# A change to a kernel

A Trainium2 kernel in raw Bass for eight cores. Each change is traced through the code before it is run; then its result is given, and at the end why.

## The inputs

From the reference program:

~~~python
kernel_name = 'mk_seq_preln_d1_jaxref_1024_a62dc0'
~~~

The reference program's inputs, by name, type and shape, before any split over the cores:

~~~text
L0_attn_x: float32 [8, 2048, 1024]
L0_attn_W_charge: float32 [1, 1024]
L0_attn_b_charge: float32 [1]
L0_attn_W_shell: float32 [64, 1024]
L0_attn_b_shell: float32 [64]
L0_attn_omega: float32 [32, 64]
L0_attn_rff_bias: float32 [32]
L0_attn_W_combine: float32 [64, 320]
L0_attn_W_v: float32 [1024, 1024]
L0_attn_b_v: float32 [1024]
L0_attn_W_out: float32 [1024, 1024]
L0_attn_b_out: float32 [1024]
L0_attn_log_temp: float32 []
L0_ffn_gate_w: float32 [16, 1024]
L0_ffn_expert_bias: float32 [16]
L0_ffn_w1: float32 [16, 512, 1024]
L0_ffn_b1: float32 [16, 512]
L0_ffn_w2: float32 [16, 1024, 512]
L0_ffn_b2: float32 [16, 1024]
L0_ffn_w3: float32 [16, 512, 1024]
L0_ffn_b3: float32 [16, 512]
L0_ffn_sw1: float32 [1024, 1024]
L0_ffn_sb1: float32 [1024]
L0_ffn_sw2: float32 [1024, 1024]
L0_ffn_sb2: float32 [1024]
L0_ffn_sw3: float32 [1024, 1024]
L0_ffn_sb3: float32 [1024]
~~~

## The kernel

This version passes the check below. Parts that the changes do not touch are left out, as marked.

~~~python
import math
import numpy as np
import ml_dtypes
import concourse.bass as bass
import concourse.mybir as mybir
from concourse.bass_utils import run_bass_kernel_spmd
F32 = mybir.dt.float32
BF16 = mybir.dt.bfloat16
AF = mybir.ActivationFunctionType
ALU = mybir.AluOpType
AX = mybir.AxisListType
I32 = mybir.dt.int32
N = 2048
D = 1024
NTT = 16
NDC = 8
DFF = 512
NE = 16
FDFF = 1024
RFF_SCALE = math.sqrt(2.0 / 64.0) * math.sqrt(math.exp(-0.5))
MAGS = [math.sqrt(abs((-1.0) ** m / math.factorial(m)) + 1e-10) for m in range(5)]
TWO_PI = 2.0 * math.pi
C1 = 6.28125
C2 = TWO_PI - C1
PI_LO = float(np.nextafter(np.float32(np.pi), np.float32(0.0)))
DECAY = 0.03
BIGC = 12582912.0
CONSTVALS = [1e-5, 1.0, math.pi / 2, -0.5, -1.0, 0.5, 0.0, 0.1, BIGC, -BIGC, 0.0, 0.0]
SMALL = [("sq", 1024), ("gate", 128), ("om", 128), ("wc", 192), ("bv", 8)]
BIASES = [("sq", 1), ("rff", 1), ("lt", 1), ("ebias", 16), ("b1", 64), ("b3", 64), ("sb1", 8), ("sb3", 8)]
NSMALL, NBIAS = sum(n for _, n in SMALL), sum(n for _, n in BIASES)
def column_of(table):
    at, out = 0, {}
    for nm, n in table:
        out[nm] = slice(at, at + n)
        at += n
    return out
SMALL_AT, BIAS_AT = column_of(SMALL), column_of(BIASES)
WEIGHT_SHAPES = {
# ... lines 40 to 45 left out
SB = 320
TB = 256
NOV = (2 * N - 1) // TB
NBLK = NE + NOV
NTILE = 3 * NE + 2 * NOV
NSLOT = NTILE * 128
OVER = NE * 384
PRECAST = (1, 3, 5, 7)
UNUSED = 4.0 * N
ROUTE_ROW = [
# ... lines 56 to 65 left out
    def __init__(self, sem, known):
        self.sem = sem
        self.known = known
        self.at = {}
        self.n = 0
    def tick(self, *name):
        self.n += 1
        self.at[name] = self.n
        return self.sem, 1
    def of(self, *name):
        return self.sem, self.known.get(name, 1)
    def last(self):
        return self.sem, max(self.n, 1)
def program(known):
    nc = bass.Bass("TRN2", target_bir_lowering=False)
    x_in = nc.dram_tensor("x_in", [N, D], F32, kind="ExternalInput").ap()
    out = nc.dram_tensor("out", [N, D], F32, kind="ExternalOutput").ap()
    W = {k: nc.dram_tensor(k, shp, F32, kind="ExternalInput").ap() for k, shp in WEIGHT_SHAPES.items()}
    w13_bf = nc.dram_tensor("w13_bf", [max(1, len(PRECAST)), 128, 8192], BF16, kind="Internal").ap()
    w2_bf = nc.dram_tensor("w2_bf", [max(1, len(PRECAST)), 128, 4096], BF16, kind="Internal").ap()
    hs_dr = nc.dram_tensor("hs_dr", [2, 128, 8192], BF16, kind="Internal").ap()
    sw13_bf = nc.dram_tensor("sw13_bf", [2, 128, 8192], BF16, kind="Internal").ap()
    ln2_dr = nc.dram_tensor("ln2_dr", [N, D], BF16, kind="Internal").ap()
    y_dr = nc.dram_tensor("y_dr", [2 * N, D], F32, kind="Internal").ap()
# ... lines 90 to 92 left out
    cv = np.tile(np.array(CONSTVALS, np.float32)[None, :], (128, 1))
# ... lines 94 to 99 left out
    route_np = np.concatenate([np.tile(row[None, :], (128, 1)), p_], axis=1)
# ... lines 101 to 103 left out
    A = nc.alloc_sbuf_tensor
# ... lines 105 to 108 left out
    hbuf = A("hbuf", [128, 8192], BF16)
    scr8 = A("scr8", [128, 2048], F32)
    pPT = A("pPT", [128, 2048], BF16)
    stage = [A("stage0", [128, 1024], BF16), A("stage1", [128, 1024], BF16)]
# ... lines 113 to 115 left out
    idf = A("idf", [128, 128], F32)
# ... lines 117 to 133 left out
    gatew = scr8[:, 512:768]
# ... lines 135 to 148 left out
    NR = sum(len(v) for _, v in ROUTE_ROW)
# ... lines 150 to 158 left out
    sidx = keepi[:, k0 + 110:k0 + 110 + NTILE]
    flag_f = rtmp[:, 0:NTILE]
    widx = keepi[:, k0 + 188:k0 + 188 + NOV]
    bo1 = keepf[:, k0 + 204:k0 + 264]
    bo3 = keepf[:, k0 + 264:k0 + 324]
    onehot = keepf[0:16, k0 + 324:k0 + 324 + NOV]
    token_f = keepf[:, k0 + 340:k0 + 340 + NTILE]
    at_place = [warena[:, 16384 + i * 1024: 17408 + i * 1024] for i in range(2)]
    at_tile = [warena[:, 18432:19680], pPT[:, 0:1248]]
    b1nat = s1a[0:16, 0:512]
    b3nat = s1c[0:16, 0:512]
    b2bf = pPT[0:16, 1024:2048]
    xg = [(stage[0][:, :], stage[1][:, :], pPT[:, 0:1024]), (pPT[:, 1024:2048], hbuf[:, 3840:4864])]
    xT = [hbuf[:, 0:2560], fmB[:, 12288:14336]]
    hT = [hbuf[:, 2560:3840], fmB[:, 14336:15360]]
    bsil = [s1a[:, 0:SB], s1c[:, 0:SB], hbuf[:, 4864:5504].bitcast(F32), hbuf[:, 5504:6144].bitcast(F32)]
    W13 = [warena[:, 8192:16384], fmA[:, 0:8192]]
    W2 = [warena[:, 16384:20480], fmA[:, 8192:12288]]
    W13o, W2o = fmB[:, 0:8192], fmB[:, 8192:12288]
    SW2 = warena[:, 8192:16384]
    SHARED_AT = (8192, 0)
    ybuf = [warena[:, i * 2048:(i + 1) * 2048].bitcast(F32) for i in range(4)]
    yall = fmA[:, :].bitcast(F32)
    ssil = [hbuf[:, 4096:5120].bitcast(F32), hbuf[:, 5120:6144].bitcast(F32)]
    gatewT = scr8[:, 1024:2048].bitcast(BF16)
# ... lines 184 to 186 left out
    P = nc.alloc_psum_tensor
    psA = P("psA", [128, 512], F32)
    psB = P("psB", [128, 512], F32)
    psG = P("psG", [128, 512], F32)
    psH = P("psH", [128, 512], F32)
    psC = P("psC", [128, 512], F32)
    psD = P("psD", [128, 512], F32)
    psE_f = P("psE", [128, 512], F32)
    psE, psG_b = psE_f[:, :].bitcast(BF16), psG[:, :].bitcast(BF16)
    psF = P("psF", [128, 512], F32)
    pe = Done(nc.alloc_semaphore("pe_done"), known.get("pe", {}))
    act = Done(nc.alloc_semaphore("act_done"), known.get("act", {}))
    dve = Done(nc.alloc_semaphore("dve_done"), known.get("dve", {}))
    pool = Done(nc.alloc_semaphore("pool_done"), known.get("pool", {}))
    sem = {}
    def landed(name):
        if name not in sem:
            sem[name] = nc.alloc_semaphore("landed_" + name)
        return sem[name]
    def lnT(dc, c0, c1):
        return fmA[:, dc * N + c0: dc * N + c1]
    def hbanks(k):
        return (psA, psB) if k == 0 else (psD, psH)
    def block_tokens(b):
        return SB if b % 2 == 0 else TB
    def block_rows(b):
        return (128, 128, 64) if b % 2 == 0 else (128, 128)
    def block_tile(b, i):
        return 3 * (b // 2) + i if b % 2 == 0 else 3 * NE + 2 * (b // 2) + i
    def hidden_bank(b, fc, w):
        return (psA, psB, psG)[(8 * b + 2 * fc + w) % 3]
    out_turn = {}
# ... lines 219 to 221 left out
    out_key = list(out_turn)
    def block_weights(b):
        x = b // 2
        return (W13[x % 2], W2[x % 2]) if b % 2 == 0 else (W13o, W2o)
    def weights_landed(kind, b):
        x = b // 2
        if b % 2:
            return landed(kind + "_over"), 16 * (x + 1)
        if x in PRECAST:
            return landed(f"{kind}_fetched"), 16 * (PRECAST.index(x) + 1)
        return landed(f"{kind}_cast{x % 2}"), 16 * (len([y for y in range(x % 2, x, 2) if y not in PRECAST]) + 1)
    def ybanks(ts):
        return (psC, psD) if ts % 2 == 0 else (psF, psH)
    wv_nat, wo_t = warena[:, 0:8192], warena[:, 8192:16384]
# ... lines 236 to 247 left out
    def tp(k, c):
        at = 4096 + c % 2 * 1536 + k * 512
        return hbuf[:, at:at + 512]
    def wvo(dc):
        return fmB[:, 12288 + dc * 1024: 13312 + dc * 1024] if dc < 4 else warena[:, 12288 + dc * 1024: 13312 + dc * 1024]
    def vpp(kt):
        return fmB[:, kt * 1024:(kt + 1) * 1024] if kt < 12 else warena[:, kt * 1024 - 8192: kt * 1024 - 7168]
    def probsT(c, kt):
        at = (14336, 0, 8192, 0 if kt < 8 else 12288)[c] + kt * 512
        return warena[:, at:at + 512]
# ... lines 258 to 260 left out
    def ln_stage(ln, tt):
        return stage[tt % 2][:, :] if ln == 1 else ln2_ring[tt % 7]
    def ln1_bank(tt):
        return psE if tt % 2 == 0 else psG_b
# ... lines 265 to 269 left out
    def pair(*key):
        return (psC, psD) if pair_turn[key] % 2 == 0 else (psF, psH)
    def pair_freed(*key):
        kind, i = pair_key[pair_turn[key] - 2]
        return act.of("wvev1", i) if kind == "w" else dve.of("beff1") if kind == "b" else \
            act.of("vev1", i) if kind == "v" else dve.of("x1b", i)
    def rows_beside(tt):
        c, r = divmod(tt, 4)
        tiles = (r, 4 + r) if c == 0 else (8 + r,) if c == 1 else (12 + r,) if c == 2 else ()
        return [(qi, b) for qi in tiles for b in range(qi // 4 + 1)]
    def keys_beside(tt):
        c, r = divmod(tt, 4)
        return [(c - 1, c * r + i) for i in range(c)]
# ... lines 283 to 297 left out
    def score_bank(*key):
        return (psA, psB)[score_turn[key] % 2]
    def score_freed(*key):
        n = score_turn[key] - 2
        if n < 0:
            return dve.of("t2", 4 + n)
        kind, a, b = score_key[n]
        return dve.of("rmx", a, b) if kind == "r" else act.of("exp", a, b) if kind == "t" else act.of("mxe", a)
    def den_bank(qi):
        return psG if qi < 4 or qi % 2 == 0 else psB
    def den_freed(qi):
        return dve.of("gev", gates_after(qi - 3)[-1]) if qi >= 4 and gates_after(qi - 3) else             dve.of("rden", qi - 1 if qi <= 4 else qi - 2)
    def gates_after(qi):
        return [tt - 1 for tt in turned_after(qi) if tt >= 1]
    def turned_after(qi):
        return [qi - 3] if 3 <= qi < 8 else [5, 6] if qi == 8 else [qi - 2] if qi > 8 else []
    def gpsimd_program(e):
        e.wait_ge(*dve.of("ones"))
        e.affine_select(idbf[:, :], ones1[:, :], [[1, 128]], ALU.is_equal, 0.0,
                        channel_multiplier=-1).then_inc(*pool.tick("idbf"))
        e.dma_start(out=bout_row, in_=W["L0_attn_b_out"][None, :]).then_inc(landed("bo"), 16)
        for g in range(8):
# ... lines 320 to 324 left out
        def pieces(ap):
            return ap.rearrange("p (a b) -> p a b", b=2048)
        def expert_hidden(x):
            return W["w13"][x * 128:(x + 1) * 128, :]
        def expert_output(x):
            return W["w2"][x * 128:(x + 1) * 128, :]
        def cast_hidden(x):
            e.dma_start(out=pieces(W13[x % 2]), in_=pieces(expert_hidden(x))).then_inc(landed(f"w13_cast{x % 2}"), 16)
        def cast_output(x):
            e.dma_start(out=pieces(W2[x % 2]), in_=pieces(expert_output(x))).then_inc(landed(f"w2_cast{x % 2}"), 16)
        def cast_shared(half):
            at = SHARED_AT[half]
            e.dma_start(out=pieces(warena[:, at:at + 8192]), in_=pieces(W["sw13"][half])
                        ).then_inc(landed(f"sw13_{half}"), 16)
        for i, x in enumerate(PRECAST):
            e.dma_start(out=pieces(w13_bf[i]), in_=pieces(expert_hidden(x))).then_inc(landed(f"cw13_{x}"), 16)
# ... lines 341 to 346 left out
        assert NE * 128 == N
        def gather_x(b):
            for i, n in enumerate(block_rows(b)):
                c = block_tile(b, i)
                e.indirect_dma_start(out=xg[b % 2][i][0:n, :], out_offset=None, in_=ln2_dr,
                                     in_offset=bass.IndirectOffsetOnAxis(ap=gidx[0:n, c:c + 1], axis=0),
                                     bounds_check=lim_x, oob_is_err=False).then_inc(landed(f"xg{b % 2}"), 16)
        def gather_hidden(j):
            e.indirect_dma_start(out=W13o, out_offset=None, in_=W["w13"],
                                 in_offset=bass.IndirectOffsetOnAxis(ap=widx[:, j:j + 1], axis=0),
                                 bounds_check=lim_x, oob_is_err=False).then_inc(landed("w13_over"), 16)
        def gather_output(j):
            e.indirect_dma_start(out=W2o, out_offset=None, in_=W["w2"],
                                 in_offset=bass.IndirectOffsetOnAxis(ap=widx[:, j:j + 1], axis=0),
                                 bounds_check=lim_x, oob_is_err=False).then_inc(landed("w2_over"), 16)
        def scatter_y(b, i):
            n, c, r = block_rows(b)[i], block_tile(b, i), out_turn[b, i] % 4
            e.wait_ge(*dve.of("yev", b, i))
            e.indirect_dma_start(out=y_dr,
                                 out_offset=bass.IndirectOffsetOnAxis(ap=sidx[0:n, c:c + 1], axis=0),
                                 in_=ybuf[r][0:n, :], in_offset=None,
                                 bounds_check=lim_y, oob_is_err=False).then_inc(landed(f"ysc{r}"), 16)
        e.wait_ge(*pe.of("sh3", 0, 3, 3))
        cast_hidden(0)
        e.wait_ge(*pe.of("places", 3))
        cast_output(0)
        for i in range(7):
            e.wait_ge(landed(f"ln2s{i}"), LN2_STORES[i])
        e.wait_ge(*dve.of("gidx"))
        gather_x(0)
        e.wait_ge(*dve.of("shm", 31))
        e.memset(xg[1][1], 0.0).then_inc(*pool.tick("xz1", 1))
        e.wait_ge(*pool.last())
        gather_x(1)
        if 1 not in PRECAST:
            cast_hidden(1)
            cast_output(1)
        e.wait_ge(landed("hs0"), 16)
        gather_hidden(0)
        e.wait_ge(landed("hs1"), 16 * 4)
        gather_output(0)
        e.wait_ge(*pe.of("btr2", 0))
        gather_x(2)
        for b in range(NBLK + 1):
            x = b // 2
            if b >= 1:
                scatter_y(b - 1, 0)
            if b % 2 == 0 and b + 3 < NBLK:
                e.wait_ge(*pe.of("btr", b + 1))
                gather_x(b + 3)
            if b >= 1:
                scatter_y(b - 1, 1)
            if b % 2 and b + 3 < NBLK:
                e.wait_ge(*pe.of("btr2", b + 1))
                gather_x(b + 3)
            if b % 2 and x + 1 < NOV:
                e.wait_ge(*pe.of("bh", b))
                gather_hidden(x + 1)
            if b % 2 == 0 and x + 2 < NE and x + 2 not in PRECAST:
                e.wait_ge(*pe.of("bh", b))
                cast_hidden(x + 2)
            if b == NBLK - 3:
                e.wait_ge(*pe.of("bh", b))
                e.dma_start(out=pieces(SW2), in_=pieces(W["sw2"])).then_inc(landed("sw2"), 16)
            if b % 2 and b >= 1:
                scatter_y(b - 1, 2)
            x = (b - 1) // 2
            if b >= 1 and (b - 1) % 2 and x + 1 < NOV:
                e.wait_ge(*pe.of("by", b - 1, 1))
                gather_output(x + 1)
            if b % 2 and x + 2 < NE and x + 2 not in PRECAST:
                e.wait_ge(*pe.of("by", b - 1, 2))
                cast_output(x + 2)
            if b == NBLK - 2:
                e.wait_ge(*pe.of("btr2", NBLK - 1))
                e.memset(gate_rows, 1.0).then_inc(*pool.tick("gate1"))
                e.memset(bias_rows, 0.0).then_inc(*pool.tick("bias0"))
                e.wait_ge(*pool.last())
                e.dma_start(out=b2bf, in_=W["L0_ffn_b2"]).then_inc(landed("b2"), 16)
                e.dma_start(out=bias_rows[32:33, :], in_=W["L0_ffn_sb2"][None, :]).then_inc(landed("sb2"), 16)
    def hidden_part(ap, tc):
        return ap.rearrange("p (f t) -> p f t", t=2048)[:, :, tc * 512:(tc + 1) * 512]
    def sync_program(e):
# ... lines 430 to 446 left out
        def fetch_hidden(i, x):
            e.wait_ge(landed(f"cw13_{x}"), 16)
            if x >= 2:
                e.wait_ge(*pe.of("bh", 2 * (x - 2)))
            e.dma_start(out=W13[x % 2], in_=w13_bf[i]).then_inc(landed("w13_fetched"), 16)
        def fetch_output(i, x):
            e.wait_ge(landed(f"cw2_{x}"), 16)
            if x >= 2:
                e.wait_ge(*pe.of("by", 2 * (x - 2), 2))
            e.dma_start(out=W2[x % 2], in_=w2_bf[i]).then_inc(landed("w2_fetched"), 16)
        e.wait_ge(*dve.of("widx"))
        e.dma_start(out=b1nat, in_=W["L0_ffn_b1"]).then_inc(landed("b1nat"), 16)
        e.dma_start(out=b3nat, in_=W["L0_ffn_b3"]).then_inc(landed("b3nat"), 16)
        e.wait_ge(*dve.of("shm", 15))
        e.dma_start(out=hs_dr[0], in_=fmB[:, 0:8192]).then_inc(landed("hs0"), 16)
        for tc in range(4):
            e.wait_ge(*dve.of("shm", 19 + 4 * tc))
            e.dma_start(out=hidden_part(hs_dr[1], tc), in_=hidden_part(fmB[:, 8192:16384], tc)
                        ).then_inc(landed("hs1"), 16)
        for i, x in enumerate(PRECAST):
            fetch_hidden(i, x)
            fetch_output(i, x)
        e.wait_ge(*pe.of("by", NBLK - 2, 1))
        for half in range(2):
            e.dma_start(out=fmB[:, half * 8192:(half + 1) * 8192], in_=hs_dr[half]).then_inc(landed(f"hsr{half}"), 16)
        for r in range(4):
            e.wait_ge(landed(f"ysc{r}"), 16 * len(range(r, len(out_turn), 4)))
        for ts in range(NTT):
            r = ts % 4
            if ts >= 4:
                e.wait_ge(*dve.of("yadd2", ts - 4))
            e.dma_start(out=yall[:, r * 2048: r * 2048 + 1024], in_=y_dr[ts * 128:(ts + 1) * 128, :]
                        ).then_inc(landed(f"yt{r}"), 16)
            e.dma_start(out=yall[:, r * 2048 + 1024: r * 2048 + 2048], in_=y_dr[N + ts * 128: N + (ts + 1) * 128, :]
                        ).then_inc(landed(f"yt{r}"), 16)
        for r in range(4):
            e.wait_ge(landed(f"out{r}"), 16 * NTT // 4)
    def tensor_program(e):
        def group(ps, pairs, first=True, final=True):
            n = len(pairs)
            for i, (l, r) in enumerate(pairs):
                m = e.matmul(ps, l, r, start=first and i == 0, stop=final and i == n - 1)
            return m
        def group2(pc, pd, lhs, rc, rd_, pre_c=(), pre_d=(), first=True, final=True):
            for i, (l, r) in enumerate(pre_c):
                e.matmul(pc, l, r, start=i == 0, stop=False)
            for i, (l, r) in enumerate(pre_d):
                e.matmul(pd, l, r, start=i == 0, stop=False)
            n = len(lhs)
            for i, l in enumerate(lhs):
                opens = first and i == 0 and not pre_c
                closes = final and i == n - 1
                e.matmul(pc, l, rc[i], start=opens, stop=closes)
                m = e.matmul(pd, l, rd_[i], start=opens, stop=closes)
            return m
        def transposes(outs, ins, iden):
            for o, i in zip(outs, ins):
                b, p = i.base_partition(), i.shape[0]
                m = e.transpose(o, i, iden[b:b + p, b:b + p])
            return m
        def ln_transpose(ln, tt):
            e.wait_ge(*dve.of("lnm", ln, tt))
            bank = ln1_bank(tt) if ln == 1 else psE
            transposes([bank[:, dc * 128:(dc + 1) * 128] for dc in range(8)],
                       [ln_stage(ln, tt)[:, dc * 128:(dc + 1) * 128] for dc in range(8)],
                       idbf).then_inc(*pe.tick("lntr", ln, tt))
        e.wait_ge(*pool.of("idbf"))
        for s in range(20):
            if s < NTT:
# ... lines 516 to 527 left out
            if s % 4 == 3 and 7 <= s:
                c = (s - 7) // 4
                e.wait_ge(*act.of("sqr", c))
                if c >= 1:
                    e.wait_ge(*dve.of("n2m", c - 1))
                group(psF[0:64, :], [(ones_f[0:64, :], kbuf[c % 2][0:64, :])]).then_inc(*pe.tick("n2", c))
        def proj(c):
            e.wait_ge(*dve.of("shn", c))
            if c < 2:
                e.wait_ge(*act.of("evac", 2 + c))
            else:
                e.wait_ge(*dve.of("t2", c - 2))
            group((psA, psB)[c % 2][:, :], [(w_om, shn[c])]).then_inc(*pe.tick("proj", c))
        def phi(c):
            e.wait_ge(*dve.of("tp1", c))
            if c < 2:
                e.wait_ge(*act.of("lnev", 1, 14 + c))
            else:
                e.wait_ge(*dve.of("phik", c - 2))
            group((psE_f, psG)[c % 2][0:64, :], [(w_c[0], tp(0, c)), (w_c[1], tp(1, c)), (w_c[2], tp(2, c)[0:64, :])]
                  ).then_inc(*pe.tick("phi", c))
        def fold(dc):
            pc, pd = pair("w", dc)
            if dc == 0:
                e.wait_ge(landed("wv"), 16)
                e.wait_ge(landed("woT"), 16)
            if dc == 1:
                e.wait_ge(*dve.of("n2m", 3))
            if dc >= 2:
                e.wait_ge(*pair_freed("w", dc))
            group2(pc[:, :], pd[:, :], [wv_nat[:, m * 1024 + dc * 128: m * 1024 + (dc + 1) * 128] for m in range(8)],
                   [wo_t[:, m * 1024: m * 1024 + 512] for m in range(8)],
                   [wo_t[:, m * 1024 + 512:(m + 1) * 1024] for m in range(8)]).then_inc(*pe.tick("wvo", dc))
# ... lines 561 to 584 left out
        def row_scores(qi, b):
            c, r = divmod(qi, 4)
            ps = score_bank("r", qi, b)
            w = 512 if b < c else (r + 1) * 128
            e.wait_ge(*score_freed("r", qi, b))
            e.wait_ge(*dve.of("phik", c))
            m = e.matmul(ps[:, 0:w], phiQ[0:64, qi * 128:(qi + 1) * 128], phiK[0:64, b * 512: b * 512 + w],
                         start=True, stop=b < c)
            if b == c:
                m = e.matmul(ps[:, r * 128:(r + 1) * 128], idbf[:, :], cmask[:, :], start=False, stop=True)
            m.then_inc(*pe.tick("rs", qi, b))
        def max_rows(c):
            e.wait_ge(*score_freed("m", c, 0))
            e.wait_ge(*dve.of("mx3", c))
            transposes([score_bank("m", c, 0)[:, :].bitcast(BF16)[64:67, r * 128:(r + 1) * 128] for r in range(4)],
                       [mx3[:, r * 3:(r + 1) * 3] for r in range(4)], idbf).then_inc(*pe.tick("mxt", c))
        def key_scores(c, kt):
            ps = score_bank("t", c, kt)
            r0 = max(0, kt - 4 * c) * 128
            e.wait_ge(*score_freed("t", c, kt))
            e.wait_ge(*act.of("mxe", c))
            m = e.matmul(ps[:, r0:512], phiK[0:67, kt * 128:(kt + 1) * 128], phiQ[0:67, c * 512 + r0:(c + 1) * 512],
                         start=True, stop=kt < 4 * c)
            if kt >= 4 * c:
                m = e.matmul(ps[:, r0:r0 + 128], cmask[:, :], idbf[:, :], start=False, stop=True)
            m.then_inc(*pe.tick("ks", c, kt))
# ... lines 611 to 630 left out
        def gate(tt, bank):
            e.wait_ge(*act.of("lnev", 2, tt))
            at = 32 + tt % 2 * 16
            group(bank[:, at:at + 16], [(lnT(dc, tt * 128, (tt + 1) * 128), wgate[:, dc * 16:(dc + 1) * 16])
                                       for dc in range(NDC)]).then_inc(*pe.tick("g", tt))
        def turn_ln2(tt):
            if tt >= 1:
                e.wait_ge(*act.of("lnev", 2, tt - 1))
            else:
                e.wait_ge(*dve.of("phik", 2))
            ln_transpose(2, tt)
# ... lines 642 to 675 left out
        def block_transpose(b, i):
            n = block_rows(b)[i]
            if i == 0:
                e.wait_ge(landed(f"xg{b % 2}"), 16 * len(block_rows(b)) * (b // 2 + 1))
            if i > 0:
                e.wait_ge(*act.of("xtev", b, i - 1))
            elif b > 0:
                e.wait_ge(*act.of("xtev", b - 1, len(block_rows(b - 1)) - 1))
            transposes([psE[:, dc * n:(dc + 1) * n] for dc in range(8)],
                       [xg[b % 2][i][0:n, dc * 128:(dc + 1) * 128] for dc in range(8)],
                       idbf).then_inc(*pe.tick(("btr0", "btr", "btr2")[i], b))
        for half in range(2):
            HB = SHARED_AT[half]
            e.wait_ge(landed(f"sw13_{half}"), 16)
            for tc in range(4):
                if half == 0 and tc == 3:
                    e.wait_ge(*act.of("lnev", 2, NTT - 1))
                for fc in range(4):
# ... lines 694 to 702 left out
                    group(p1[:, :], [(warena[:, HB + dc * 512 + fc * 128: HB + dc * 512 + (fc + 1) * 128],
                                      lnT(dc, tc * 512, (tc + 1) * 512)) for dc in range(NDC)]
                          ).then_inc(*pe.tick("sh1", half, tc, fc))
                    if j >= 2:
                        e.wait_ge(*dve.of("shm", j - 2))
                    group(p3[:, :], [(warena[:, HB + 4096 + dc * 512 + fc * 128: HB + 4096 + dc * 512 + (fc + 1) * 128],
                                      lnT(dc, tc * 512, (tc + 1) * 512)) for dc in range(NDC)]
                          ).then_inc(*pe.tick("sh3", half, tc, fc))
                    if 27 <= j < 30:
                        block_transpose(0, j - 27)
# ... lines 713 to 731 left out
                    if j == 15:
# ... lines 733 to 741 left out
                        m.then_inc(*pe.tick("bsel"))
        def block_hidden(b, half):
            w13, nb = block_weights(b)[0], block_tokens(b)
            if half == 0:
                e.wait_ge(*weights_landed("w13", b))
                e.wait_ge(*act.of("xtev", b, len(block_rows(b)) - 1))
            for fc in (2 * half, 2 * half + 1):
                for w in range(2):
                    g = 8 * b + 2 * fc + w
                    if g >= 3:
                        e.wait_ge(*(act.of("bsi", (g - 3) // 2) if g % 2 else dve.of("hm", (g - 3) // 2)))
                    m = group(hidden_bank(b, fc, w)[:, 0:nb],
                              [(w13[:, w * 4096 + dc * 512 + fc * 128: w * 4096 + dc * 512 + (fc + 1) * 128],
                                xT[b % 2][:, dc * nb:(dc + 1) * nb]) for dc in range(NDC)])
                    m.then_inc(*(pe.tick("bh", b) if (fc, w) == (3, 1) else pe.tick("bg", b, fc, w)))
        def block_out(b, i):
            w2, nb, n, u = block_weights(b)[1], block_tokens(b), block_rows(b)[i], out_turn[b, i]
            if i == 0:
                e.wait_ge(*weights_landed("w2", b))
                e.wait_ge(*dve.of("hm", 4 * b + 3))
            pc, pd = ybanks(u)
            if u >= 2:
                e.wait_ge(*dve.of("yev", *out_key[u - 2]))
            group2(pc[0:n, :], pd[0:n, :],
                   [hT[b % 2][:, fc * nb + i * 128: fc * nb + i * 128 + n] for fc in range(4)],
                   [w2[:, fc * 1024: fc * 1024 + 512] for fc in range(4)],
                   [w2[:, fc * 1024 + 512:(fc + 1) * 1024] for fc in range(4)]
                   ).then_inc(*pe.tick("by", b, i))
        e.wait_ge(*dve.of("shm", 31))
        e.wait_ge(*dve.of("bo3"))
        for b in range(NBLK + 1):
            for half in range(2):
                if b < NBLK:
                    block_hidden(b, half)
                if b + 1 < NBLK:
                    block_transpose(b + 1, half)
                if b >= 1:
                    block_out(b - 1, half)
            if b % 2:
                if b + 1 < NBLK:
                    block_transpose(b + 1, 2)
                block_out(b - 1, 2)
        for b4 in range(4):
            if b4:
                e.wait_ge(*dve.of("gtev", b4 - 1))
            else:
                e.wait_ge(*dve.of("yev", NBLK - 1, 2))
            transposes([psF[0:16, i * 128:(i + 1) * 128] for i in range(4)],
                       [gatew[:, (b4 * 4 + i) * 16:(b4 * 4 + i + 1) * 16] for i in range(4)],
                       idf).then_inc(*pe.tick("gtr", b4))
        e.wait_ge(landed("sw2"), 16)
        e.wait_ge(landed("hsr0"), 16)
        e.wait_ge(landed("hsr1"), 16)
        e.wait_ge(landed("b2"), 16)
        e.wait_ge(landed("sb2"), 16)
        e.wait_ge(*dve.of("gtev", 3))
        for ts in range(NTT):
            pc, pd = ybanks(ts)
            if ts >= 2:
                e.wait_ge(*dve.of("sye1", ts - 2))
            gT = gate_rows[:, ts * 128:(ts + 1) * 128]
            group2(pc[:, :], pd[:, :],
                   [fmB[:, fcg * 2048 + ts * 128: fcg * 2048 + (ts + 1) * 128] for fcg in range(8)],
                   [SW2[:, fcg * 1024: fcg * 1024 + 512] for fcg in range(8)],
                   [SW2[:, fcg * 1024 + 512:(fcg + 1) * 1024] for fcg in range(8)],
                   pre_c=[(gT, bias_rows[:, 0:512])], pre_d=[(gT, bias_rows[:, 512:1024])]
                   ).then_inc(*pe.tick("sy", ts))
    def scalar_program(e):
        for g in range(0, 8, 2):
            e.dma_start(out=xres[:, g * 2048:(g + 1) * 2048].rearrange("p (t d) -> p t d", d=D),
                        in_=x_in[g * 256:(g + 1) * 256, :].rearrange("(t p) d -> p t d", p=128)
                        ).then_inc(landed(f"x{g}"), 16)
# ... lines 814 to 822 left out
        def ln_rstd(ln, tt):
            ag = aggo[:, tt % 2 * 2: tt % 2 * 2 + 2]
            lc = lncol[:, tt % 2 * 2: tt % 2 * 2 + 2]
            e.wait_ge(*dve.of("bag", ln, tt))
            e.activation(lc[:, 0:1], ag[:, 1:2], AF.Ln, bias=1e-5).then_inc(*act.tick("lnv", ln, tt))
            e.wait_ge(*act.last())
            e.activation(lc[:, 1:2], lc[:, 0:1], AF.Exp, scale=-0.5).then_inc(*act.tick("rstd", ln, tt))
        def ln_evict(ln, tt):
            bank = ln1_bank(tt) if ln == 1 else psE
            e.wait_ge(*pe.of("lntr", ln, tt))
            if ln == 2:
                e.dma_start(out=ln2_dr[tt * 128 + 64:(tt + 1) * 128, :], in_=ln_stage(2, tt)[64:128, :]
                            ).then_inc(landed(f"ln2s{tt % 7}"), 16)
            if ln == 2 and tt % 4 == 0:
                e.wait_ge(*pe.of("vp", tt + 3))
            e.copy(fmA_3d[:, :, tt * 128:(tt + 1) * 128],
                   bank.rearrange("p (c t) -> p c t", t=128)).then_inc(*act.tick("lnev", ln, tt))
# ... lines 840 to 861 left out
        def fold_evict(dc):
            pc, pd = pair("w", dc)
            e.wait_ge(*pe.of("wvo", dc))
            e.copy(wvo(dc)[:, 0:512], pc[:, :]).then_inc(*act.tick("wvev0", dc))
            e.copy(wvo(dc)[:, 512:1024], pd[:, :]).then_inc(*act.tick("wvev1", dc))
        def turns(c):
            e.wait_ge(*dve.of("prb", c))
            e.activation(kbuf[c % 2], (psA, psB)[c % 2][:, :], AF.Copy, bias=BIGC, scale=1.0 / TWO_PI
                         ).then_inc(*act.tick("k", c))
            e.wait_ge(*act.last())
            e.activation(kbuf[c % 2], kbuf[c % 2], AF.Copy, bias=-BIGC).then_inc(*act.tick("kr", c))
        def sines(c):
            e.wait_ge(*dve.of("tcl", c))
            if c >= 2:
                e.wait_ge(*pe.of("phi", c - 2))
            e.activation(tp(0, c), tbuf[c % 2], AF.Sin).then_inc(*act.tick("sin", c))
            e.activation(kbuf[c % 2][64:128, :], scr8[64:128, c * 512:(c + 1) * 512], AF.Square
                         ).then_inc(*act.tick("q2", c))
            e.wait_ge(*act.last())
            e.activation(tbuf[c % 2][64:128, :], kbuf[c % 2][64:128, :], AF.Square).then_inc(*act.tick("q4", c))
        e.activation(scr8[64:128, :], scr8[64:128, :], AF.Tanh).then_inc(*act.tick("tanh"))
        turns(0)
        turns(1)
# ... lines 885 to 897 left out
        def exp_keys(c, kt):
            r0 = max(0, kt - 4 * c) * 128
            e.wait_ge(*pe.of("ks", c, kt))
            if c == 2 and kt == 0:
                e.wait_ge(*pe.of("wvo", 7))
            if c == 3 and kt == 0:
                e.wait_ge(*pe.of("pv", 7))
            e.activation(probsT(c, kt)[:, r0:512], score_bank("t", c, kt)[:, r0:512], AF.Exp, scale=cols[:, 3:4]
                         ).then_inc(*act.tick("exp", c, kt))
        def max_evict(c):
            e.wait_ge(*pe.of("mxt", c))
            e.copy(phiQ[64:67, c * 512:(c + 1) * 512], score_bank("m", c, 0)[:, :].bitcast(BF16)[64:67, 0:512]
                   ).then_inc(*act.tick("mxe", c))
        def beside_values(tt):
            if tt >= 4 and tt % 4 == 0:
                max_evict(tt // 4 - 1)
            for c, kt in keys_beside(tt):
                exp_keys(c, kt)
            pc, pd = pair("v", tt)
            e.wait_ge(*pe.of("vp", tt))
            if tt == 4:
                e.wait_ge(*dve.of("phik", 3))
            e.copy(vpp(tt)[:, 0:512], pc[:, :]).then_inc(*act.tick("vev0", tt))
            e.copy(vpp(tt)[:, 512:1024], pd[:, :]).then_inc(*act.tick("vev1", tt))
        for tt in range(12):
            beside_values(tt)
# ... lines 924 to 936 left out
        def xt_evict(b, i):
            n, nb = block_rows(b)[i], block_tokens(b)
            e.wait_ge(*pe.of(("btr0", "btr", "btr2")[i], b))
            if b >= 2 and i == 0:
                e.wait_ge(*pe.of("bh", b - 2))
            if b == 1 and i == 0:
                e.wait_ge(landed("hs1"), 16 * 4)
            e.copy(xT[b % 2].rearrange("p (c t) -> p c t", t=nb)[:, :, i * 128: i * 128 + n],
                   psE[:, 0:8 * n].rearrange("p (c t) -> p c t", t=n)).then_inc(*act.tick("xtev", b, i))
        for j in range(32):
            half, tc, fc = j // 16, j // 4 % 4, j % 4
            e.wait_ge(*pe.of("sh1", half, tc, fc))
            if j >= 2:
                e.wait_ge(*dve.of("shm", j - 2))
            if j == 3:
                e.wait_ge(*dve.of("gev", NTT - 1))
                e.activation(s1c[:, 0:256], s1a[:, 0:256], AF.Sigmoid).then_inc(*act.tick("gsig"))
            e.activation(ssil[j % 2], hbanks(j % 2)[0][:, :], AF.Silu,
                         bias=bsb1[:, half * 4 + fc: half * 4 + fc + 1]).then_inc(*act.tick("ssi", j))
            if j < 2:
                ln_evict(2, NTT - 2 + j)
# ... lines 958 to 960 left out
        for b in range(NBLK):
            nb, x = block_tokens(b), b // 2
            for fc in range(4):
                n = 4 * b + fc
                bias = bb1[:, fc * 16 + x: fc * 16 + x + 1] if b % 2 == 0 else bo1[:, fc * NOV + x: fc * NOV + x + 1]
                e.wait_ge(*pe.of("bg", b, fc, 0))
                if n >= 4:
                    e.wait_ge(*dve.of("hm", n - 4))
                e.activation(bsil[n % 4][:, 0:nb], hidden_bank(b, fc, 0)[:, 0:nb], AF.Silu, bias=bias
                             ).then_inc(*act.tick("bsi", n))
                if fc % 2 and b + 1 < NBLK:
                    xt_evict(b + 1, fc // 2)
            if b % 2 and b + 1 < NBLK:
                xt_evict(b + 1, 2)
        for g in range(NTT):
            e.wait_ge(*dve.of("yadd2", g))
            e.dma_start(out=out[g * 128:(g + 1) * 128, :], in_=xres[:, g * D:(g + 1) * D]
                        ).then_inc(landed(f"out{g % 4}"), 16)
    def vector_program(e):
        def after_own():
            e.wait_ge(*dve.last())
        e.memset(ones1[:, :], 1.0).then_inc(*dve.tick("ones"))
        e.memset(ones_f[:, :], 1.0).then_inc(*dve.tick("onesf"))
        e.memset(phiK[64:67, :], 1.0).then_inc(*dve.tick("onesk"))
        e.wait_ge(landed("small"), 16)
        e.tensor_copy(wsq, wstage[:, 0:1024]).then_inc(*dve.tick("ev_sq"))
        e.tensor_copy(wsm[:, :], wstage[:, 1024:NSMALL]).then_inc(*dve.tick("ev_small"))
# ... lines 988 to 998 left out
        e.reciprocal(cols[:, 3:4], cols[:, 5:6]).then_inc(*dve.tick("invt"))
        e.wait_ge(*pool.of("idbf"))
        e.tensor_copy(idf[:, :], idbf[:, :]).then_inc(*dve.tick("idf"))
        def ln_stats(ln, tt):
            par = tt % 2
            bn = bno[:, par * 12:(par + 1) * 12]
            xt = xres[:, tt * D:(tt + 1) * D]
            e.bn_stats(bn[:, 0:6], xt[:, 0:512]).then_inc(*dve.tick("bna", ln, tt))
            e.bn_stats(bn[:, 6:12], xt[:, 512:1024]).then_inc(*dve.tick("bnb", ln, tt))
            after_own()
            e.bn_aggr(aggo[:, par * 2:(par + 1) * 2], bn).then_inc(*dve.tick("bag", ln, tt))
        def ln_scale(ln, tt):
            par = tt % 2
            e.wait_ge(*act.of("rstd", ln, tt))
            if ln == 1 and tt >= 2:
                e.wait_ge(*pe.of("lntr", 1, tt - 2))
            elif ln == 2 and tt >= 7:
                e.wait_ge(*pe.of("lntr", 2, tt - 7))
                e.wait_ge(landed(f"ln2s{tt % 7}"), 32 * (tt // 7))
            elif ln == 2:
                e.wait_ge(*pe.of("lntr", 1, NTT - 1))
            e.tensor_scalar(ln_stage(ln, tt), xres[:, tt * D:(tt + 1) * D], aggo[:, par * 2: par * 2 + 1],
                            lncol[:, par * 2 + 1: par * 2 + 2], ALU.subtract, ALU.mult).then_inc(*dve.tick("lnm", ln, tt))
        for s in range(23):
# ... lines 1023 to 1028 left out
            if s % 4 == 0 and 8 <= s:
                c = (s - 8) // 4
                e.wait_ge(*pe.of("n2", c))
                e.tensor_scalar_max(tbuf[c % 2][0:64, :], psF[0:64, :], 1e-24).then_inc(*dve.tick("n2m", c))
            if s % 4 == 2 and 10 <= s:
                c = (s - 10) // 4
# ... lines 1035 to 1037 left out
        def phases(c):
            ps = (psA, psB)[c % 2][:, :]
            e.wait_ge(*pe.of("proj", c))
            e.tensor_scalar(ps, ps, rff, 64.0 * TWO_PI, ALU.add, ALU.add).then_inc(*dve.tick("prb", c))
        def reduced(c):
            ps = (psA, psB)[c % 2][:, :]
            e.wait_ge(*act.of("kr", c))
            e.scalar_tensor_tensor(tbuf[c % 2], kbuf[c % 2], -C1, ps, ALU.mult, ALU.add).then_inc(*dve.tick("t1", c))
            after_own()
            e.scalar_tensor_tensor(tbuf[c % 2], kbuf[c % 2], -C2, tbuf[c % 2], ALU.mult, ALU.add
                                   ).then_inc(*dve.tick("t2", c))
            after_own()
            e.tensor_scalar(tbuf[c % 2], tbuf[c % 2], PI_LO, -PI_LO, ALU.min, ALU.max).then_inc(*dve.tick("tcl", c))
# ... lines 1051 to 1063 left out
        def features(c):
            ps = (psE_f, psG)[c % 2][0:64, :]
            e.wait_ge(*pe.of("phi", c))
            if c == 0:
                e.wait_ge(landed("qexp"), 16)
                e.wait_ge(landed("kexp"), 16)
            e.tensor_tensor(phiQ[0:64, c * 512:(c + 1) * 512], ps, qexp_t[:, c * 512:(c + 1) * 512], ALU.mult
                            ).then_inc(*dve.tick("phiq", c))
            e.tensor_tensor(phiK[0:64, c * 512:(c + 1) * 512], ps, kexp_t[:, c * 512:(c + 1) * 512], ALU.mult
                            ).then_inc(*dve.tick("phik", c))
# ... lines 1074 to 1109 left out
        def row_maxima(tt):
            for qi, b in rows_beside(tt):
                w = 512 if b < qi // 4 else (qi % 4 + 1) * 128
                e.wait_ge(*pe.of("rs", qi, b))
                e.reduce_max(mxp[:, qi * 4 + b: qi * 4 + b + 1], score_bank("r", qi, b)[:, 0:w], AX.X
                             ).then_inc(*dve.tick("rmx", qi, b))
# ... lines 1116 to 1130 left out
        def gate(tt, bank):
            at = 32 + tt % 2 * 16
            e.wait_ge(*pe.of("g", tt))
            e.tensor_copy(s1a[:, tt * 16:(tt + 1) * 16], bank[:, at:at + 16]).then_inc(*dve.tick("gev", tt))
# ... lines 1135 to 1147 left out
        def v3(ap):
            return ap.rearrange("p (a b) -> p a b", b=16)
        def turned(ap):
            return ap.rearrange("p (b a) -> p a b", a=16)
        def per_token(ap):
            return ap.unsqueeze(2).broadcast_to([128, 16, 16])
        def per_expert(ap):
            return ap.unsqueeze(1).broadcast_to([128, 16, 16])
# ... lines 1156 to 1158 left out
        def pick(mask):
            after_own()
            e.reduce_max(best, v3(biased), AX.X).then_inc(*dve.tick("best"))
            after_own()
            e.tensor_tensor(v3(rtmp), v3(biased), per_token(best), ALU.is_equal).then_inc(*dve.tick("ties"))
            after_own()
            e.tensor_tensor(v3(rtmp), v3(rtmp), per_expert(rc["rev"]), ALU.mult).then_inc(*dve.tick("ranked"))
            after_own()
            e.reduce_max(cand, v3(rtmp), AX.X).then_inc(*dve.tick("first"))
            after_own()
            e.tensor_tensor(v3(mask), v3(rtmp), per_token(cand), ALU.is_equal).then_inc(*dve.tick("mask"))
        def routing():
# ... lines 1171 to 1205 left out
            e.wait_ge(*pe.of("rank"))
            e.tensor_copy(rtot, psF[:, 256:512]).then_inc(*dve.tick("rtot"))
            after_own()
            e.tensor_tensor_scan(rinc, rc["keep"], rtot, 0.0, ALU.mult, ALU.add).then_inc(*dve.tick("rinc"))
            after_own()
            e.tensor_tensor(rtot, rinc, rtot, ALU.subtract).then_inc(*dve.tick("rexc"))
            after_own()
            e.tensor_tensor(rpos, psF[:, 0:256], rtot, ALU.add).then_inc(*dve.tick("rpos"))
            yield
            count = rinc.rearrange("p (b a) -> p b a", a=16)[:, :, 15:16]
# ... lines 1216 to 1267 left out
            e.tensor_tensor(cmp3, rsum.unsqueeze(1).broadcast_to([128, NOV, 16]),
                            rc["jj"].unsqueeze(2).broadcast_to([128, NOV, 16]), ALU.is_le).then_inc(*dve.tick("exc"))
            after_own()
            e.reduce_sum(excol[:, 0:NOV], cmp3, AX.X).then_inc(*dve.tick("ex"))
            after_own()
            e.tensor_scalar(onehot, excol[0:16, 0:NOV], rc["p"][0:16, :], None, ALU.is_equal
                            ).then_inc(*dve.tick("onehot"))
            e.tensor_scalar(widx, excol[:, 0:NOV], 128.0, rc["p"], ALU.mult, ALU.add).then_inc(*dve.tick("widx"))
        after_own()
        route = routing()
        for j in range(32):
            half, tc, fc = j // 16, j // 4 % 4, j % 4
            fcg = half * 4 + fc
            e.wait_ge(*pe.of("sh3", half, tc, fc))
            e.wait_ge(*act.of("ssi", j))
            e.scalar_tensor_tensor(fmB[:, fcg * 2048 + tc * 512: fcg * 2048 + (tc + 1) * 512],
                                   hbanks(j % 2)[1][:, :], bsb3[:, fcg: fcg + 1], ssil[j % 2], ALU.add, ALU.mult
                                   ).then_inc(*dve.tick("shm", j))
            if j < 3:
                gate(NTT - 3 + j, psG)
            if j >= 2:
                next(route, None)
            if j == 13:
                e.wait_ge(*pe.of("places", 3))
                e.tensor_copy(flag_f, psF[:, NTILE:2 * NTILE]).then_inc(*dve.tick("slp"))
                after_own()
                e.scalar_tensor_tensor(token_f, psF[:, 0:NTILE], 128.0, flag_f, ALU.mult, ALU.add
# ... lines 1295 to 1305 left out
            if j == 16:
                e.wait_ge(*pe.of("bsel"))
                e.tensor_copy(bo1, psC[:, 0:4 * NOV]).then_inc(*dve.tick("bo1"))
                e.tensor_copy(bo3, psC[:, 64:64 + 4 * NOV]).then_inc(*dve.tick("bo3"))
        after_own()
        def evict_y(b, i):
            n, u = block_rows(b)[i], out_turn[b, i]
            pc, pd = ybanks(u)
            e.wait_ge(*pe.of("by", b, i))
            if u >= 4:
                e.wait_ge(landed(f"ysc{u % 4}"), 16 * (u // 4))
            e.tensor_copy(ybuf[u % 4][0:n, 0:512], pc[0:n, :]).then_inc(*dve.tick("yev0", b, i))
            e.tensor_copy(ybuf[u % 4][0:n, 512:1024], pd[0:n, :]).then_inc(*dve.tick("yev", b, i))
        for b in range(NBLK + 1):
            nb, x = block_tokens(b), b // 2
            for fc in range(4):
                n = 4 * b + fc
                if b < NBLK:
                    bias = bb3[:, fc * 16 + x: fc * 16 + x + 1] if b % 2 == 0 else bo3[:, fc * NOV + x: fc * NOV + x + 1]
                    e.wait_ge(*act.of("bsi", n))
                    e.wait_ge(*(pe.of("bh", b) if fc == 3 else pe.of("bg", b, fc, 1)))
                    if fc == 0 and b >= 2:
                        e.wait_ge(*pe.of("by", b - 2, len(block_rows(b - 2)) - 1))
                    e.scalar_tensor_tensor(hT[b % 2][:, fc * nb:(fc + 1) * nb], hidden_bank(b, fc, 1)[:, 0:nb], bias,
                                           bsil[n % 4][:, 0:nb], ALU.add, ALU.mult).then_inc(*dve.tick("hm", n))
                if fc % 2 and b >= 1:
                    evict_y(b - 1, fc // 2)
            if b % 2:
                evict_y(b - 1, 2)
        e.wait_ge(*pool.of("gate1"))
        for b4 in range(4):
            e.wait_ge(*pe.of("gtr", b4))
            e.tensor_copy(gatewT[0:16, b4 * 512:(b4 + 1) * 512], psF[0:16, 0:512]).then_inc(*dve.tick("gtev", b4))
        for ts in range(NTT):
            pc, pd = ybanks(ts)
            r = ts % 4
            xs = xres[:, ts * D:(ts + 1) * D]
            e.wait_ge(*pe.of("sy", ts))
            e.tensor_tensor(xs[:, 0:512], pc[:, :], xs[:, 0:512], ALU.add).then_inc(*dve.tick("sye0", ts))
            e.tensor_tensor(xs[:, 512:1024], pd[:, :], xs[:, 512:1024], ALU.add).then_inc(*dve.tick("sye1", ts))
            e.wait_ge(landed(f"yt{r}"), 32 * (ts // 4 + 1))
            after_own()
            e.scalar_tensor_tensor(xs, yall[:, r * 2048: r * 2048 + 1024], gval[:, ts: ts + 1], xs, ALU.mult, ALU.add
                                   ).then_inc(*dve.tick("yadd1", ts))
            after_own()
            e.scalar_tensor_tensor(xs, yall[:, r * 2048 + 1024: r * 2048 + 2048], gval[:, 16 + ts: 17 + ts], xs,
                                   ALU.mult, ALU.add).then_inc(*dve.tick("yadd2", ts))
    with nc.Block() as block:
        block.tensor(tensor_program)
# ... lines 1355 to 1359 left out
def build_nc():
    _, counted = program({})
    nc, again = program(counted)
    assert again == counted
    return nc
_NC_CACHE = {}
def laid_out(inputs):
    g = {k: np.asarray(v, dtype=np.float32) for k, v in inputs.items() if k != "L0_attn_x"}
    def on_partitions(w):
        return w.T.reshape(-1, 128, w.shape[0]).transpose(1, 0, 2).reshape(128, -1)
# ... lines 1370 to 1380 left out
    small[0:64, SMALL_AT["om"]] = np.tile(g["L0_attn_omega"].T, (1, 4))
# ... lines 1382 to 1385 left out
    biases[:, BIAS_AT["rff"]] = np.tile(g["L0_attn_rff_bias"], 4)[:, None]
# ... lines 1387 to 1394 left out
def kernel(**inputs):
    x = np.ascontiguousarray(np.asarray(inputs["L0_attn_x"], dtype=np.float32))
    if "nc" not in _NC_CACHE:
        _NC_CACHE["nc"] = build_nc()
    nc = _NC_CACHE["nc"]
    warr = laid_out(inputs)
    in_maps = [dict(x_in=x[c], **warr) for c in range(8)]
    res = run_bass_kernel_spmd(nc, in_maps, core_ids=list(range(8)))
    return np.stack([np.asarray(r["out"]) for r in res.results], axis=0)
~~~

## The check

Each version is built for the chip and then run in the instruction-level simulator with its race detector on. The run must end, and the outputs must be finite and agree with the reference within bounds. A version can fail by a data race, a semaphore race, a deadlock, NaN or inf, wrong values, a read of memory that it has not written, or a refusal by the build. The simulator fills memory that was never written with NaN and refuses most reads of bytes that still belong to an earlier tile.

## Change 1, to the kernel above

~~~diff
--- before.py
+++ after.py
@@ -168,7 +168,7 @@
     b1nat = s1a[0:16, 0:512]
     b3nat = s1c[0:16, 0:512]
     b2bf = pPT[0:16, 1024:2048]
-    xg = [(stage[0][:, :], stage[1][:, :], pPT[:, 0:1024]), (pPT[:, 1024:2048], hbuf[:, 3840:4864])]
+    xg = [(stage[0][:, :], stage[1][:, :], pPT[:, 0:1024]), (pPT[:, 1024:2048], scr8[:, 1024:1536].bitcast(BF16))]
     xT = [hbuf[:, 0:2560], fmB[:, 12288:14336]]
     hT = [hbuf[:, 2560:3840], fmB[:, 14336:15360]]
     bsil = [s1a[:, 0:SB], s1c[:, 0:SB], hbuf[:, 4864:5504].bitcast(F32), hbuf[:, 5504:6144].bitcast(F32)]
@@ -203,6 +203,7 @@
         if name not in sem:
             sem[name] = nc.alloc_semaphore("landed_" + name)
         return sem[name]
+    GATE_BANKS = (psA, psB, psG, psE_f)
     def lnT(dc, c0, c1):
         return fmA[:, dc * N + c0: dc * N + c1]
     def hbanks(k):
@@ -373,12 +374,12 @@
         for i in range(7):
             e.wait_ge(landed(f"ln2s{i}"), LN2_STORES[i])
         e.wait_ge(*dve.of("gidx"))
-        gather_x(0)
-        e.wait_ge(*dve.of("shm", 31))
         e.memset(xg[1][1], 0.0).then_inc(*pool.tick("xz1", 1))
         e.wait_ge(*pool.last())
+        gather_x(0)
         gather_x(1)
         if 1 not in PRECAST:
+            e.wait_ge(*dve.of("shm", 31))
             cast_hidden(1)
             cast_output(1)
         e.wait_ge(landed("hs0"), 16)
@@ -402,6 +403,9 @@
             if b % 2 and x + 1 < NOV:
                 e.wait_ge(*pe.of("bh", b))
                 gather_hidden(x + 1)
+            if b >= 1 and (b - 1) % 2 and (b - 1) // 2 + 1 < NOV:
+                e.wait_ge(*pe.of("by", b - 1, 1))
+                gather_output((b - 1) // 2 + 1)
             if b % 2 == 0 and x + 2 < NE and x + 2 not in PRECAST:
                 e.wait_ge(*pe.of("bh", b))
                 cast_hidden(x + 2)
@@ -411,9 +415,6 @@
             if b % 2 and b >= 1:
                 scatter_y(b - 1, 2)
             x = (b - 1) // 2
-            if b >= 1 and (b - 1) % 2 and x + 1 < NOV:
-                e.wait_ge(*pe.of("by", b - 1, 1))
-                gather_output(x + 1)
             if b % 2 and x + 2 < NE and x + 2 not in PRECAST:
                 e.wait_ge(*pe.of("by", b - 1, 2))
                 cast_output(x + 2)
@@ -466,8 +467,8 @@
         for i, x in enumerate(PRECAST):
             fetch_hidden(i, x)
             fetch_output(i, x)
-        e.wait_ge(*pe.of("by", NBLK - 2, 1))
         for half in range(2):
+            e.wait_ge(*(pe.of("by", NBLK - 2, 1) if half else pe.of("bh", NBLK - 2)))
             e.dma_start(out=fmB[:, half * 8192:(half + 1) * 8192], in_=hs_dr[half]).then_inc(landed(f"hsr{half}"), 16)
         for r in range(4):
             e.wait_ge(landed(f"ysc{r}"), 16 * len(range(r, len(out_turn), 4)))
@@ -775,26 +776,24 @@
                     block_hidden(b, half)
                 if b + 1 < NBLK:
                     block_transpose(b + 1, half)
+                if b == NBLK and half == 0:
+                    e.wait_ge(*dve.of("hm", 4 * NBLK - 1))
+                    for b4 in range(4):
+                        transposes([GATE_BANKS[b4][0:16, i * 128:(i + 1) * 128] for i in range(4)],
+                                   [gatew[:, (b4 * 4 + i) * 16:(b4 * 4 + i + 1) * 16] for i in range(4)],
+                                   idf).then_inc(*pe.tick("gtr", b4))
                 if b >= 1:
                     block_out(b - 1, half)
             if b % 2:
                 if b + 1 < NBLK:
                     block_transpose(b + 1, 2)
                 block_out(b - 1, 2)
-        for b4 in range(4):
-            if b4:
-                e.wait_ge(*dve.of("gtev", b4 - 1))
-            else:
-                e.wait_ge(*dve.of("yev", NBLK - 1, 2))
-            transposes([psF[0:16, i * 128:(i + 1) * 128] for i in range(4)],
-                       [gatew[:, (b4 * 4 + i) * 16:(b4 * 4 + i + 1) * 16] for i in range(4)],
-                       idf).then_inc(*pe.tick("gtr", b4))
         e.wait_ge(landed("sw2"), 16)
         e.wait_ge(landed("hsr0"), 16)
         e.wait_ge(landed("hsr1"), 16)
         e.wait_ge(landed("b2"), 16)
         e.wait_ge(landed("sb2"), 16)
-        e.wait_ge(*dve.of("gtev", 3))
+        e.wait_ge(*act.of("gtev", 3))
         for ts in range(NTT):
             pc, pd = ybanks(ts)
             if ts >= 2:
@@ -972,6 +971,10 @@
                     xt_evict(b + 1, fc // 2)
             if b % 2 and b + 1 < NBLK:
                 xt_evict(b + 1, 2)
+        e.wait_ge(*pool.of("gate1"))
+        for b4 in range(4):
+            e.wait_ge(*pe.of("gtr", b4))
+            e.copy(gatewT[0:16, b4 * 512:(b4 + 1) * 512], GATE_BANKS[b4][0:16, :]).then_inc(*act.tick("gtev", b4))
         for g in range(NTT):
             e.wait_ge(*dve.of("yadd2", g))
             e.dma_start(out=out[g * 128:(g + 1) * 128, :], in_=xres[:, g * D:(g + 1) * D]
@@ -1332,10 +1335,6 @@
                     evict_y(b - 1, fc // 2)
             if b % 2:
                 evict_y(b - 1, 2)
-        e.wait_ge(*pool.of("gate1"))
-        for b4 in range(4):
-            e.wait_ge(*pe.of("gtr", b4))
-            e.tensor_copy(gatewT[0:16, b4 * 512:(b4 + 1) * 512], psF[0:16, 0:512]).then_inc(*dve.tick("gtev", b4))
         for ts in range(NTT):
             pc, pd = ybanks(ts)
             r = ts % 4
~~~

### Trace

1. The hunks in order.
- `xg[1][1]` moves from `hbuf[:, 3840:4864]` to `scr8[:, 1024:1536].bitcast(BF16)`.
- `GATE_BANKS = (psA, psB, psG, psE_f)` is new.
- GpSimd prologue: the memset of `xg[1][1]`, `gather_x(0)` and `gather_x(1)` now follow `dve.of("gidx")`. The wait on `shm` 31 moves under `if 1 not in PRECAST`, which is false.
- GpSimd loop: `gather_output` moves ahead of `cast_hidden`.
- Sync: the reload of `hs_dr[0]` waits on `bh` 29 in place of `by` 29,1.
- Tensor: the gate transposes move into iteration `b == NBLK`, half 0, on four banks. The waits on `yev(NBLK - 1, 2)` and on DVE `gtev` go. An ACT `gtev` 3 wait precedes the `sy` loop.
- Scalar gains the four gate evictions, and Vector loses them.

2. Size and lifetime of the new `xg[1][1]`. 512 fp32 columns give 1024 bf16 columns, the same shape as before. `gatew = scr8[:, 512:768]` is disjoint. `gatewT = scr8[:, 1024:2048].bitcast(BF16)` overlaps. NOV = 4095 // 256 = 15 and NBLK = 31, so the last odd block is 29, and PE transposes its second tile in iteration 28. The GpSimd memset `gate_rows` waits on `btr2` of block 30, issued at the end of PE iteration 29. The Trainium skill's TensorE page says matmuls start and complete in program order, so block 29 has been read by then.

3. Does anything still use `scr8[:, 1024:1536]` when the memset runs after `gidx`? The routing buffers are declared in lines left out, so users after `gidx` cannot be ruled in or out. The memset fills all 128 partitions before the gather, and `pool.last()` separates them, so a row of `xg[1][1]` that `gather_x(1)` skips as out of bounds holds zero.

4. Which orders left with the `shm` 31 wait?
- `gather_x(1)` also writes `pPT[:, 1024:2048]`, and `at_tile[1]` is `pPT[:, 0:1248]`. GpSimd has already waited on `places` 3 before `cast_output(0)`.
- `gather_hidden(0)` reads `widx` and writes `fmB[:, 0:8192]`. It waits on `hs0`; sync issued that store after `dve.of("widx")` and `shm` 15. The first half of `fmB` is written by j = 0..15.
- `gather_output(0)` waits for all four `hs1` stores, the last of which follows `shm` 31.

These orders survive through other waits.

5. `gather_output` moved. It fires for even b from 2. At b = 2 it waits on `by(1, 1)` and fetches index 1; at b = 28 it waits on `by(27, 1)` and fetches index 14; at b = 30 the index is 15, so it is skipped. `scatter_y(b - 1, 1)` just before it waits on `yev(b - 1, 1)`, which follows the same `by`. No new blocking arises. The remaining `x = (b - 1) // 2` still serves `cast_output`.

6. The `hs_dr[0]` reload. It writes `fmB[:, 0:8192]`, which is `W13o`. Its last reader is `block_hidden(29)`, ending in `bh` 29. `W2o`, `xT[1]` and `hT[1]` lie in the other half, still under `by(29, 1)`. The DRAM read after the `hs0` store is covered: GpSimd waited on `hs0` before the gather that PE waited on. That ordering stands.

7. Are the gate banks free at the transposes? PE waits on `hm` 123, the last. `hm` n waits on `bsi` n, and both queues run in order, so every read of `psA`, `psB` and `psG` by ACT and DVE is over. `psE` was last read by `xtev(30, 2)`, on which `block_hidden(30, 0)` already waited. The outputs are 16 × 512 fp32, one bank each, with fp32 inputs and `idf`. The bank-collision warning finds no reader here.

8. ACT's new copies. PSUM to SBUF bf16 is legal for ScalarE. `pool.of("gate1")` precedes the write of `gatewT`, and `pe.of("gtr", b4)` precedes each read. `gate1` needs only `btr2` 30. `hm` 123 comes on DVE before `evict_y(29, 1)` and needs nothing from the moved transposes, so no cycle appears. `act.of("gtev", 3)` matches `act.tick("gtev", b4)`.

9. The removed block carried `e.wait_ge(*dve.of("yev", NBLK - 1, 2))`. What did it protect besides `psF`? In the `sy` loop, `if ts >= 2: e.wait_ge(*dve.of("sye1", ts - 2))` leaves ts = 0 and ts = 1 with no wait of their own. `ybanks(0)` is `psC, psD` and `ybanks(1)` is `psF, psH`.

10. Who holds those banks then? Output tiles number 16 × 3 + 15 × 2 = 78. The definition of `out_turn` is left out, but `ybanks(u)` alternates by turn, and `block_out` reuses a pair only after the eviction two turns back. In PE's emission order the last two are `block_out(30, 1)` and `block_out(30, 2)`, which take the two pairs. DVE reads them in `evict_y(30, 1)` and `evict_y(30, 2)`. With turns 76 and 77, these are `psC, psD` and `psF, psH`. `block_out(30, 2)` waits on the eviction of turn 75, `yev(30, 0)`, and not on `yev(30, 1)`.

11. Does any remaining wait before `sy(0)` imply `yev(30, 1)` or `yev(30, 2)`?
- `sw2` was issued after `bh` 28.
- `hsr0` and `hsr1` follow `bh` 29 and `by(29, 1)`.
- `b2` and `sb2` follow `btr2` 30.
- ACT `gtev` 3 follows `gate1`, `gtr` 3 and ACT's own queue, whose last DVE dependence is on `hm`.

None does. The scatters that wait on `yev(30, ·)` are waited for only by sync, before its `yt` loads, and PE waits on none of those before `sy(0)`.

12. Consequence. `sy(0)` begins with `pre_c` matmuls with `start=True` into `psC`, and into `psD`, while `tensor_copy(ybuf[...], pc)` of turn 76 may still be reading. `sy(1)` does the same to `psF, psH` for turn 77. The PSUM page of the Trainium skill states that a TensorE write and a VectorE read on one bank and quadrant at once raise a collision and return wrong data. The pair is unordered on any schedule, since no semaphore chain links them.

13. Weighing. The doubtful `scr8` placement in step 3 rests on unseen lines. The missing eviction wait in steps 9 to 12 rests on printed lines and holds on every schedule as an absent ordering. The race detector should report PE's write to `psC` or `psD` against DVE's read; altered values would come second. The forecast is a data race in the output PSUM banks at the turn to the shared expert.

Verdict before the run: it fails with a data race (chance of passing: 4 in 100).

### Result

The version failed with a data race.

~~~text
PsumBankConflict: PSUM bank conflict (core 0): PE WRITE(psC) and the earlier DVE READ(psC) both use PSUM bank 4, partitions 0-31, and nothing orders them: the earlier instruction is DVE instruction #701 and engine PE is only synchronized with DVE instructions through #700.
Prior Instruction I-9278 : DVE TensorCopy out=[dt.float32@warena_set:[[10240, 128], [1, 512]]] in=[dt.float32@psC_set:[[512, 128], [1, 512]]]  update:S[dve_done]++1
Current Instruction I-6279 :  PE Matmult out=[dt.float32@psC_set:[[512, 128], [1, 512]]] in=[dt.bfloat16@pPT_set+1024:[[2048, 33], [1, 512]], dt.bfloat16@scr8_set+2048:[[4096, 33], [1, 128]]] start_tensor_calc=True stop_tensor_calc=False tile_size=(64, 128) tile_position=(0, 0) 
~~~

## Trying a fix

Steps 9 to 12 found it. PE's `psC` write is the 33-row `pre_c` matmul of `sy(0)`; DVE #701, into `ybuf[0]`, is turn 76, `yev0` of (30, 1). PE's knowledge ends at #700, turn 75. Turn 77 leaves `psF, psH` equally open, so both turns must be covered.

~~~diff
--- before.py
+++ after.py
@@ -799,4 +799,6 @@
             if ts >= 2:
                 e.wait_ge(*dve.of("sye1", ts - 2))
+            else:
+                e.wait_ge(*dve.of("yev", NBLK - 1, ts + 1))
             gT = gate_rows[:, ts * 128:(ts + 1) * 128]
             group2(pc[:, :], pd[:, :],
~~~

`sy(0)` now waits for `yev(30, 1)` and `sy(1)` for `yev(30, 2)`, so both bank pairs have been read before `start=True` writes them. DVE reaches those evictions from `by(30, 1)` and `by(30, 2)`, which PE issues earlier, so no cycle arises. The run had already got past the routing and the new `scr8` tile. What remains is a fault in the shared-expert tail or in the values, which looks unlikely. Chance of passing: 91 in 100.

The patched version passed the check.

The run confirms that a wait for `yev(30, 1)` and `yev(30, 2)` closes the fault; the patched version was not run on a chip. The patch cures it and keeps every part of the change. Each wait names the second copy of its eviction, so the first matmul of `sy(0)` or `sy(1)` is held until both banks of its pair have been read. No run tested the `sy(1)` wait or the hunks of change 1 alone, so none is proven on its own.

## Why change 1 failed

In the passing kernel, `e.wait_ge(*dve.of("yev", NBLK - 1, 2))` covered both last evictions, since DVE runs in order. The later wait on `dve.of("gtev", 3)` covered them too, because those copies followed the evictions on DVE. By the PSUM page of the Trainium skill, two engines on one bank and quadrant must be ordered. On a chip an overlap gives a collision error and wrong read data; an early overwrite would also corrupt the tile.

The trace in hindsight. The forecast was right. Steps 9 to 12 decided it and hold: the lost `yev` wait, the two bank pairs of turns 76 and 77, and the check that no other wait reaches `yev(30, 1)`. Step 3 rested on left-out lines for other users of `scr8[:, 1024:1536]`; the patched version passes with that buffer and with the moved memset, so the check raises no objection there. Step 8's sentence that `gate1` needs only `btr2` 30 is too narrow: GpSimd first passes `scatter_y(28, 2)`, which waits on `yev(28, 2)`. That eviction needs `by(28, 2)` from PE iteration 29, before the moved transposes, so the conclusion that no cycle appears stands. Step 10's turn numbers rested on the left-out `out_turn`; the message's `psC` agrees with an even turn 76. The conflict on `psF, psH` for `sy(1)` is not in the message, which reports only `psC`; the patched version orders it too.

To carry over. When a wait is dropped, moved, or replaced by one on another engine's semaphore, list every later instruction that relied on that wait, especially first trips of a loop whose own guard starts at `ts >= 2`, and find what still orders them after the banks' last readers.
